# A change to a kernel

A Trainium2 kernel in raw Bass. Each change is traced through the code before it is run; then its result is given, and at the end why.

## The inputs

From the reference program:

~~~python
kernel_name = 'mk_hybrid_d1_jaxref_r8_a54e73'
~~~

The reference program's inputs, by name, type and shape:

~~~text
L0_attn_a_x: float32 [16, 512, 128]
L0_attn_a_Wq: float32 [128, 1024]
L0_attn_a_Wk: float32 [128, 1024]
L0_attn_a_Wv: float32 [128, 1024]
L0_attn_a_Wb: float32 [128, 8]
L0_attn_a_Wa: float32 [128, 8]
L0_attn_a_A_log: float32 [8]
L0_attn_a_dt_bias: float32 [8]
L0_attn_a_Wg: float32 [128, 1024]
L0_attn_a_o_norm_w: float32 [128]
L0_attn_a_Wo: float32 [1024, 128]
L0_attn_a_W_fc: float32 [128, 512]
L0_attn_a_W_proj: float32 [512, 128]
L0_attn_b_ln1_g: float32 [128]
L0_attn_b_ln1_b: float32 [128]
L0_attn_b_ln2_g: float32 [128]
L0_attn_b_ln2_b: float32 [128]
L0_attn_b_tm_mix_k: float32 [128]
L0_attn_b_tm_mix_v: float32 [128]
L0_attn_b_tm_mix_r: float32 [128]
L0_attn_b_time_decay: float32 [128]
L0_attn_b_time_first: float32 [128]
L0_attn_b_wk: float32 [128, 128]
L0_attn_b_wv: float32 [128, 128]
L0_attn_b_wr: float32 [128, 128]
L0_attn_b_wo: float32 [128, 128]
L0_attn_b_cm_mix_k: float32 [128]
L0_attn_b_cm_mix_r: float32 [128]
L0_attn_b_cwk: float32 [128, 512]
L0_attn_b_cwv: float32 [512, 128]
L0_attn_b_cwr: float32 [128, 128]
L0_ffn_Wg: float32 [128, 8]
L0_ffn_W1: float32 [8, 128, 512]
L0_ffn_b1: float32 [8, 512]
L0_ffn_W2: float32 [8, 512, 128]
L0_ffn_b2: float32 [8, 128]
~~~

## The kernel

This version passes the check below. Parts that the changes do not touch are left out, as marked.

~~~python
import numpy as np
import concourse.bass as bass
from concourse import mybir
from contextlib import ExitStack
F32 = mybir.dt.float32
I32 = mybir.dt.int32
BF16 = mybir.dt.bfloat16
ALU = mybir.AluOpType
ACT = mybir.ActivationFunctionType
AX = mybir.AxisListType
P = 128
B, S, D = 16, 512, 128
NT = B * S // P
TPB = S // P
H, DK = 8, 128
HG = 4
NG = H // HG
FF = 512
NF = FF // P
E = 8
# ... lines 21 to 27 left out
def bc(ap, n):
    return ap.unsqueeze(2).to_broadcast([ap.shape[0], ap.shape[1], n])
# ... lines 30 to 76 left out
def norm_phase(nc, M, tag, src, eps, eps2=None, rms=False, keep=None, affine=None, rows=None):
    with Space(nc, tag) as s:
# ... lines 79 to 85 left out
        shift = s.sb("shift", [P, NT])
# ... lines 87 to 111 left out
        def _(dve):
# ... lines 113 to 139 left out
            if eps2 is not None:
                link(nc.vector.tensor_tensor(s12[:, :], s1[:, :], s1[:, :], ALU.mult))
                link(nc.vector.tensor_tensor(shift[:, :], s12[:, :], var[:, :], ALU.mult))
                nc.vector.tensor_scalar(tmp[:, :], shift[:, :], eps2, None, ALU.add).then_inc(var_ready, 1)
# ... lines 144 to 155 left out
            dve.sem_inc(copied, 2)
# ... lines 157 to 173 left out
        def _(act):
# ... lines 175 to 178 left out
            for p in range(2):
                act.sem_inc(rows_out[p], 16)
# ... lines 181 to 191 left out
        def _(pe):
            pe.sem_inc(turned_ready, 2)
# ... lines 194 to 200 left out
def gdn_gates(nc, M, I, T, alpha_dram):
    Q = NT * H // P
    with Space(nc, "gg") as s:
# ... lines 204 to 225 left out
        def _(sp):
# ... lines 227 to 242 left out
            sp.dma_start(end_dram.rearrange("(a n) -> a n", a=1), T.g[P - 1:P, :, :].rearrange("p t h -> p (t h)")).then_inc(end_out, 16)
            sp.wait_ge(end_out, 16)
            sp.dma_start(T.end[:, :, :].rearrange("p t h -> p (t h)"), end_dram.partition_broadcast(P)).then_inc(end_out, 16)
# ... lines 246 to 265 left out
        def _(act):
# ... lines 267 to 270 left out
            nc.scalar.activation(small[:, :], small[:, :], ACT.Exp, scale=-1.0).then_inc(act_ready, 1)
# ... lines 272 to 277 left out
        def _(dve):
# ... lines 279 to 283 left out
            dve.sem_inc(z_copied, 2)
            for p in range(2):
                dve.sem_inc(z_out[p], 32)
# ... lines 287 to 311 left out
            nc.vector.tensor_copy(fl(T.beta), pt[0][:, :])
            nc.vector.tensor_copy(fl(T.g), pt[1][:, :]).then_inc(table_ready, 1)
def gdn_phase(nc, M, I):
    alpha_dram = nc.dram_tensor("alpha_dram", [NT * H, P], F32, kind="Internal").ap()
    with Space(nc, "gt") as tb:
        class T:
            beta = tb.sb("beta", [P, NT, H])
            g = tb.sb("g", [P, NT, H])
            end = tb.sb("end", [P, NT, H])
        gdn_gates(nc, M, I, T, alpha_dram)
        gdn_main(nc, M, I, T, alpha_dram)
def gdn_main(nc, M, I, T, alpha_dram):
    with Space(nc, "gd") as s:
        w_all = s.sb("w_all", [P, 4, H * DK])
        wo = s.sb("wo", [P, H, D])
        o_norm = s.sb("o_norm", [P, 1])
        mask_t = s.sb("mask_t", [P, 1, P], I32)
        four_ident = s.sb("four_ident", [P, HG, P])
        eps_o = s.sb("eps_o", [P, 1])
        eps_1 = s.sb("eps_1", [P, 1])
# ... lines 332 to 339 stand in the diff
        inv = split(inv_all)
        neg_lt_all, inv_t_all = ([whole(f"{n}{par}") for par in range(2)] for n in ("neg_lt", "inv_t"))
        neg_lt, inv_t = ([split(t) for t in pair] for pair in (neg_lt_all, inv_t_all))
        BLOCKS, SQ = H * NB, BASE * BASE
        LINKS = 2 * (BASE // 2 - 1) + 5
        base_a = s.sb("base_a", [BLOCKS, SQ])
        base_w = s.sb("base_w", [BLOCKS, 2, SQ])
        prod = s.sb("prod", [BLOCKS, 512])
        corner = s.sb("corner", [BLOCKS, 64])
        HEAD = NB * (BASE * P + BASE)
# ... lines 350 to 370 stand in the diff
        sequence = [use for use, _, _ in order]
        leveled = [use for use, which, _ in order if isinstance(which, float)]
        place, uses = {}, {f"{n}{i}": [] for n, count in (("W", 4), ("Y", 2), ("Z", 2)) for i in range(count)}
        for use, _, banks in order:
            for g in range(NG if use != "out" else 1):
                name = banks[0] + banks[1 + g]
                place[use, g] = name, len(uses[name])
                uses[name].append((use, g))
        bank = {n: s.ps(n) for n in uses}
# ... lines 380 to 386 stand in the diff
        corner_turned = [s.sem(f"corner_turned{g}") for g in range(NG)]
        loaded, prepared, alpha_in, wait_taken, copy_wait_taken, corner_wait_taken, scale_wait_taken = (
            s.sem(n) for n in ("loaded", "prepared", "alpha_in", "wait_taken", "copy_wait_taken", "corner_wait_taken", "scale_wait_taken"))
        (zeroed, neg_out, base_in, base_link, base_out, inv_in, inv_t_in) = (
            s.sem(n) for n in ("zeroed", "neg_out", "base_in", "base_link", "base_out", "inv_in", "inv_t_in"))
        sp_wait_taken = s.sem("sp_wait_taken")
        block = s.block()
        flat = lambda x: x[:, :, :].rearrange("p h n -> p (h n)")
        hs = lambda g: slice(g * HG, (g + 1) * HG)
# ... lines 396 to 401 left out
        def narrow(x, l):
            return x.rearrange("p (h a s) -> p h a s", h=HG, s=1 << l)
        def place_of(use, g):
            return bank[place[use, g][0]]
        def half(x, l, which):
            return x.rearrange("p h (a two s) -> p h a two s", two=2, s=1 << l)[:, :, :, which, :]
        def shift(b, c, n):
            c += n
            return (b - 1, c + TPB) if c < 0 else (b + 1, c - TPB) if c >= TPB else (b, c)
        def past(use, g, b, c):
            b, c = shift(b, c, -role[use])
            name, at = place[use, g]
            return len(uses[name]) * (TPB * b + c + 1) + at
        def bank_of(use, g):
            return place[use, g][0]
        def wait_full(eng, use, g, b, c):
            eng.wait_ge(filled[bank_of(use, g)], past(use, g, b, c) + 1)
        def wait_drained(eng, use, g, b, c):
            eng.wait_ge(drained[bank_of(use, g)], past(use, g, b, c) + 1)
        def wait_free(eng, use, g, b, c):
            n = past(use, g, b, c)
# ... lines 423 to 429 stand in the diff
                eng.wait_ge(made[name], NG * (TPB * b + c) + g + 1)
        def per_token(table, b, c, g):
            return table[:, bass.ds(b * TPB + c, 1), hs(g)].rearrange("p a h -> p (a h)")
        def schedule(eng, step):
            def at(b, c, prev=True, cur=True, ahead=True):
                step(b, c, shift(b, c, -1) if prev else None, cur, shift(b, c, 1) if ahead else None)
            at(-1, TPB - 1, prev=False, cur=False)
            at(0, 0, prev=False)
            with eng.Fori(0, (B - 1) // ROUND) as i:
                for n in range(ROUND):
                    for c in range(1, TPB + 1):
                        at(*shift(ROUND * i + n, c, 0))
            for c in range(1, TPB):
                at(B - 1, c, ahead=c + 1 < TPB)
            at(B, 0, cur=False, ahead=False)
        @block.sync
        def _(sp):
# ... lines 447 to 451 left out
            row = lambda t: alpha_dram[bass.ds(t * H, H), :].rearrange("h n -> (h n)").partition_broadcast(P)
            sp.dma_start(alpha[:, :], row(0)).then_inc(alpha_in, 16)
            sp.wait_ge(prepared, 3)
            for n in range(2):
                for g in range(NG):
                    sp.dma_start(by_token(inv_dram[n], hs(g)), y_s[g][:, :, :]).then_inc(zeroed, 16)
            sp.wait_ge(zeroed, 64)
            diagonal = lambda t: bass.AP(t.tensor, t.offset, [[BASE * P + BASE, BLOCKS], [P, BASE], [1, BASE]])
            def next_alpha(b, c):
                t = TPB * b + c
                wait_made(sp, "scanned", b, c, NG - 1)
                sp.sem_inc(sp_wait_taken, 1)
                if not (isinstance(t, int) and t + 1 == NT):
                    sp.dma_start(alpha[:, :], row(t + 1)).then_inc(alpha_in, 16)
            def base_blocks(b, c):
                t = TPB * b + c
                for g in range(NG):
                    wait_drained(sp, "KK", g, b, c)
                    sp.dma_start(by_token(neg_dram, hs(g)), neg_lt[c % 2][g]).then_inc(neg_out, 16)
                sp.wait_ge(neg_out, 16 * NG * t + 16 * NG)
                sp.sem_inc(sp_wait_taken, 1)
# ... lines 473 to 478 left out
                sp.sem_inc(sp_wait_taken, 1)
                if not (isinstance(t, int) and t == 0):
                    for g in range(NG):
                        wait_full(sp, f"Y{LEVELS - 1}", g, *shift(b, c, -1))
                sp.dma_start(inv_all[:, :, :, :].rearrange("p g h n -> p (g h) n"), by_token(inv_dram[1], slice(0, H))).then_inc(inv_in, 16)
                for g in range(NG):
                    wait_full(sp, "E", g, *shift(b, c, -2))
# ... lines 486 to 488 left out
                sp.sem_inc(sp_wait_taken, 1)
            def step(b, c, prev, cur, ahead):
# ... lines 491 to 495 left out
        def _(pe):
            def fill(use, g, b, c, product):
                wait_free(pe, use, g, b, c)
                for h in range(HG):
                    last = product(bank[bank_of(use, g)][:, h * P:(h + 1) * P], h)
                last.then_inc(filled[bank_of(use, g)], 1)
# ... lines 502 to 505 left out
            def project(name, n, g, b, c):
                wait_free(pe, name, g, b, c)
                wait_made(pe, "ht_copied", b, c, NG - 1)
                nc.tensor.matmul(bank[bank_of(name, g)][:, :], ht[:, :], w_all[:, n, g * 512:(g + 1) * 512],
                                 start=True, stop=True).then_inc(filled[bank_of(name, g)], 1)
            def turn_k(g, b, c):
                wait_drained(pe, "k", g, b, c)
                fill("k_t", g, b, c, turn(k_s[c % 2][g]))
            def turn_q(g, b, c):
                wait_drained(pe, "q", g, b, c)
                fill("q_t", g, b, c, turn(q_s[g]))
            def keys_keys(g, b, c):
                wait_drained(pe, "k_t", g, b, c)
                fill("KK", g, b, c, mm(k_t[g], k_t[g]))
            def keys_queries(g, b, c):
                wait_drained(pe, "q_t", g, b, c)
                fill("KQ", g, b, c, mm(k_t[g], q_t[g]))
            def keys_state(g, b, c):
                wait_drained(pe, "dS", g, *shift(b, c, -1))
                fill("KS", g, b, c, mm(k_t[g], state[g]))
            def queries_state(g, b, c):
                fill("QS", g, b, c, mm(q_t[g], state[g]))
# ... lines 528 to 534 stand in the diff
            def probs_delta(g, b, c):
                wait_drained(pe, "E", g, b, c)
                fill("PD", g, b, c, mm(attn_t[c % 2][g], delta[g]))
            def state_step(g, b, c):
                wait_made(pe, "delta_decayed", b, c, g)
                fill("dS", g, b, c, mm(k_s[c % 2][g], delta_d[g]))
            def turn_o(g, b, c):
                wait_made(pe, "o_normed", b, c, g)
                fill("o_t", g, b, c, turn(o[c % 2][g]))
            def output(b, c):
                wait_free(pe, "out", 0, b, c)
                for g in range(NG):
                    wait_drained(pe, "o_t", g, b, c)
                    for h in range(HG):
                        last = nc.tensor.matmul(bank[bank_of("out", 0)][:, 0:D], o_t[g][:, h, :], wo[:, g * HG + h, :],
                                                start=(g + h == 0), stop=(g == NG - 1 and h == HG - 1))
                last.then_inc(filled[bank_of("out", 0)], 1)
            def skip(use, g, b, c):
                wait_free(pe, use, g, b, c)
                pe.sem_inc(filled[bank_of(use, g)], 1)
            run = {"E": error, "PD": probs_delta, "dS": state_step, "KS": keys_state, "QS": queries_state, "o_t": turn_o,
                   "k_t": turn_k, "q_t": turn_q, "KK": keys_keys, "KQ": keys_queries}
            for n, name in enumerate("qkvz"):
                run[name] = lambda g, b, c, name=name, n=n: project(name, n, g, b, c)
            def step(b, c, prev, cur, ahead):
                tiles = {PREV: prev, CUR: (b, c) if cur and c else None, AHEAD: ahead}
                def both(*names):
                    for use in names:
                        for g in range(NG):
                            one(use, g)
                def one(use, g):
# ... lines 566 to 568 left out
                    else:
                        skip(use, g, *shift(b, c, role[use]))
                def low(l, g):
# ... lines 572 to 578 left out
                    pe.sem_inc(corner_wait_taken, 1)
                    for h in range(HG):
                        out = place_of(f"Y{l}", g)[:, h * P:(h + 1) * P]
                        if l == LEVELS - 1:
                            last = nc.tensor.matmul(out[HALF:P, 0:HALF], neg_lt[c % 2][g][0:HALF, h, HALF:P], inv[g][0:HALF, h, 0:HALF],
# ... lines 584 to 589 left out
                    last.then_inc(filled[bank_of(f"Y{l}", g)], 1)
                def high(l, g):
# ... lines 592 to 595 left out
                    pe.sem_inc(corner_wait_taken, 1)
                    for h in range(HG):
                        out = place_of(f"Z{l}", g)[:, h * 64:(h + 1) * 64]
                        if l == LEVELS - 1:
                            last = nc.tensor.matmul(out[0:HALF, :], y_s[g][HALF:P, h, 0:HALF], inv_t[c % 2][g][HALF:P, h, HALF:P],
                                                    start=True, stop=True, tile_position=(HALF, 0))
                            continue
                        for at in CORNERS:
                            last = nc.tensor.matmul(place_of(f"Z{l}", g)[at, h * 32:(h + 1) * 32], y_s[g][at, h, 0:HALF],
                                                    half(inv_t[c % 2][g][at, h:h + 1, at], l, HIGH)[:, 0, :, :],
                                                    start=True, stop=True, tile_position=(at.start, at.start))
                    last.then_inc(filled[bank_of(f"Z{l}", g)], 1)
                merge = {"Y": low, "Z": high}
                for use in sequence:
                    if use in leveled:
                        for g in range(NG):
                            if cur:
# ... lines 613 to 615 left out
                    elif use != "out":
                        both(use)
                    elif prev:
                        output(*prev)
                    else:
                        skip("out", 0, *shift(b, c, PREV))
# ... lines 622 to 624 left out
        def passed(eng, use, g, b, c):
            wait_full(eng, use, g, b, c)
            eng.sem_inc(drained[bank_of(use, g)], 1)
        @block.scalar
        def _(act):
            def step(b, c, prev, cur, ahead):
                def copy_out(use, tile, dest, func=ACT.Copy, only=None):
                    for g in range(NG) if only is None else (only,):
                        if tile:
                            wait_full(act, use, g, *tile)
                            nc.scalar.activation(flat(dest[g]), bank[bank_of(use, g)][:, :], func).then_inc(drained[bank_of(use, g)], 1)
                        else:
                            passed(act, use, g, *shift(b, c, role[use]))
                par, other = c % 2, (c + 1) % 2
                def level(l):
                    for g in range(NG):
                        if not cur:
                            passed(act, f"Y{l}", g, b, c)
                            continue
                        wait_full(act, f"Y{l}", g, b, c)
                        y = place_of(f"Y{l}", g)
                        if l == LEVELS - 1:
                            last = nc.scalar.activation(y_s[g][HALF:P, :, 0:HALF], y[HALF:P, :].rearrange("p (h n) -> p h n", n=P)[:, :, 0:HALF], ACT.Copy)
# ... lines 648 to 664 stand in the diff
                    o_now = o[prev[1] % 2][g]
                    for h in range(HG):
                        last = nc.scalar.activation(o_now[:, h, :], o_now[:, h, :], ACT.Copy, scale=o_unit[:, g, h:h + 1])
                    last.then_inc(made["o_normed"], 1)
                def squares(x, scratch, into):
                    for h in range(HG):
                        last = nc.scalar.activation(scratch[:, h, :], x[:, h, :], ACT.Square, accum_out=into[:, h:h + 1])
                    return last
                def key_squares(g):
                    if ahead:
                        wait_drained(act, "k", g, *ahead)
                        squares(k_s[other][g], sq_k[g], sum_k[:, g, :]).then_inc(made["k_sums"], 1)
                copy_out("q", ahead, q_s, ACT.Silu)
                if ahead:
                    if not (isinstance(b, int) and b < 0):
                        wait_full(act, "out", 0, *shift(b, c, -2))
                    for g in range(NG):
                        wait_drained(act, "q", g, *ahead)
                        squares(q_s[g], sq_q[g], sum_q[ahead[1]][:, g, :]).then_inc(made["q_sums"], 1)
                copy_out("v", ahead, v_s[other], ACT.Silu)
                for g in range(NG):
                    if prev:
                        wait_drained(act, "PD", g, *prev)
                        if g:
                            wait_made(act, "o_sums", *prev, g - 1)
                        squares(o[prev[1] % 2][g], sq_o, o_sum[:, g, :]).then_inc(made["o_sums"], 1)
                if prev:
                    for g in range(NG):
                        wait_full(act, "dS", g, *prev)
# ... lines 694 to 702 stand in the diff
                                         ACT.Sqrt, bias=eps_1[:, :]).then_inc(made["k_roots"], NG)
                if prev:
# ... lines 705 to 719 stand in the diff
        @block.gpsimd
        def _(pool):
            tt = nc.gpsimd.tensor_tensor
            def stage(b, c, cur):
                if cur:
# ... lines 725 to 737 stand in the diff
            def step(b, c, prev, cur, ahead):
                if ahead:
                    stage(*ahead, (b, c) if cur else None)
                if prev:
                    for g in range(NG):
                        decay_delta(g, *prev)
                for g in range(NG):
                    if prev:
                        pc = prev[1]
                        wait_made(pool, "o_sums", *prev, g)
# ... lines 748 to 759 stand in the diff
                        tt(state[g][:, :, :], state[g][:, :, :], bc(per_token(T.end, b, c, g), P), ALU.mult).then_inc(made["state_decayed"], 1)
            for h in range(HG):
                nc.gpsimd.tensor_copy(four_ident[:, h, :], M.ident[:, :])
            nc.gpsimd.memset(base_w[:, :, :], 0.0).then_inc(prepared, 1)
            for g in range(NG):
                last = nc.gpsimd.memset(flat(y_s[g]), 0.0)
            last.then_inc(prepared, 1)
            pool.wait_ge(prepared, 3)
            schedule(pool, step)
        @block.vector
        def _(dve):
            tt = nc.vector.tensor_tensor
            view = lambda use, g: bank[bank_of(use, g)][:, :].rearrange("p (h n) -> p h n", n=P)
            def take(use, g, b, c, dest, make):
                wait_full(dve, use, g, b, c)
                make(dest[:, :, :], view(use, g)).then_inc(drained[bank_of(use, g)], 1)
            def scan(g, b, c):
# ... lines 777 to 782 stand in the diff
                all_heads = lambda x: x[:, :, :].rearrange("p g h -> p (g h)")
                here = lambda x: x[:, bass.ds(b * TPB + c, 1), :].rearrange("p a h -> p (a h)")
                wait_made(dve, "k_sums", b, c, NG - 1)
                nc.vector.tensor_scalar(all_heads(per_square), all_heads(sum_k), 1e-6, None, ALU.add).then_inc(made["k_scale"], NG // 2)
# ... lines 787 to 797 stand in the diff
            def base_inverse(b, c, part):
                t = TPB * b + c
                links = [LINKS * t + (0 if part == 0 else BASE - 2)]
                def link(ins):
                    ins.then_inc(base_link, 1)
                    links[0] += 1
                    dve.wait_ge(base_link, links[0])
                at = lambda x, row, col, *dims: bass.AP(x.tensor, x.offset + BASE * row + col, [list(x.ap[0]), *map(list, dims)])
# ... lines 806 to 809 left out
                for row in range(BASE // 2 - 2, -1, -1) if part == 0 else ():
                    n = BASE // 2 - 1 - row
                    p = prod[:, 0:2 * n * n].rearrange("p (q t m) -> p q t m", q=2, t=n)
                    link(tt(p, at(a, row, row + 1, [two, 2], [0, n], [1, n]),
# ... lines 814 to 817 left out
                n = BASE // 2
                p = prod[:, :].rearrange("p (i j k) -> p i j k", i=n, j=n)
                link(tt(p, at(a, 0, n, [BASE, n], [0, n], [1, n]), at(w, n, n, [0, n], [1, n], [BASE, n]), ALU.mult))
                link(nc.vector.tensor_reduce(corner[:, :].rearrange("p (i j) -> p i j", i=n), p, AX.X, ALU.add))
                link(tt(p, at(w, 0, 0, [BASE, n], [0, n], [1, n]),
                        corner[:, :].rearrange("p (k j) -> p j k", k=n).unsqueeze(1).to_broadcast([BLOCKS, n, n, n]), ALU.mult))
                link(nc.vector.tensor_reduce(at(w, 0, n, [BASE, n], [1, n]), p, AX.X, ALU.add))
                turned = base_w[:, 1, :].rearrange("p (i j) -> p j i", i=BASE)
# ... lines 826 to 836 stand in the diff
                    wait_drained(dve, "QS", g, b, c)
                    take("PD", g, b, c, here, lambda out, x: tt(out, x, out, ALU.add))
                else:
                    take("PD", g, b, c, here, lambda out, x: nc.vector.tensor_copy(out, x))
            def state_next(g, b, c):
                if c:
                    wait_made(dve, "state_decayed", b, c, g)
                    take("dS", g, b, c, state[g], lambda out, x: tt(out, x, out, ALU.add))
                else:
                    take("dS", g, b, c, state[g], lambda out, x: nc.vector.tensor_copy(out, x))
            def o_variance(g, b, c):
                wait_made(dve, "o_sums", b, c, g)
                wait_made(dve, "q_sums", b, c, g)
                nc.vector.scalar_tensor_tensor(o_var[:, g, :], sum_q[c][:, g, :], float(DK) * DK * 1e-6, o_sum[:, g, :],
                                               ALU.mult, ALU.add).then_inc(made["o_vars"], 1)
            def unit_o(g, b, c):
                wait_made(dve, "o_roots", b, c, g)
                nc.vector.reciprocal(o_unit[:, g, :], o_root[:, g, :]).then_inc(made["o_units"], 1)
            def step(b, c, prev, cur, ahead):
                tiles = {PREV: prev, CUR: (b, c) if cur and c else None, AHEAD: ahead}
                def both(task, which, use=None):
                    for g in range(NG):
                        if tiles[which]:
                            task(g, *tiles[which])
                        elif use:
                            passed(dve, use, g, *shift(b, c, which))
                def level(l, g):
                    if not cur:
                        passed(dve, f"Z{l}", g, b, c)
                        return
                    z = place_of(f"Z{l}", g)
                    turned = inv_t[c % 2][g]
                    wait_full(dve, f"Z{l}", g, b, c)
                    if l == FIRST:
                        for at in CORNERS:
                            dve.sem_inc(wait_taken, 1)
                            m = half(mask_t[at, 0:1, at], l, HIGH).to_broadcast([HALF, HG, 32 >> l, 1 << l])
                            last = nc.vector.copy_predicated(half(turned[at, :, at], l, HIGH), m, narrow(z[at, 0:HG * 32], l))
                    elif l == FIRST + 1:
                        for at in QUARTERS:
                            last = nc.vector.tensor_copy(turned[at, :, at.start + 32:at.stop + 32], z[at, 0:HG * 32].rearrange("p (h n) -> p h n", h=HG))
                    else:
                        last = nc.vector.tensor_copy(turned[0:HALF, :, HALF:P], z[0:HALF, 0:256].rearrange("p (h n) -> p h n", h=HG))
                    last.then_inc(drained[bank_of(f"Z{l}", g)], 1)
                    if l == FIRST:
                        wait_drained(dve, f"Z{l}", g, b, c)
                        nc.vector.transpose(flat(inv[g]), flat(turned)).then_inc(squares_turned[g], 1)
                    elif l == FIRST + 1:
                        wait_drained(dve, f"Z{l}", g, b, c)
                        nc.vector.transpose(inv[g][32:HALF, :, 0:32], turned[0:32, :, 32:HALF]).then_inc(corner_turned[g], 1)
                def add_out():
                    if prev:
                        pb, pc = prev
                        wait_full(dve, "out", 0, pb, pc)
                        x1 = M.X1[:, bass.ds(pb * TPB + pc, 1), :].rearrange("p a d -> p (a d)")
                        tt(x1, bank[bank_of("out", 0)][:, 0:D], x1, ALU.add).then_inc(drained[bank_of("out", 0)], 1)
                    else:
                        passed(dve, "out", 0, *shift(b, c, PREV))
                both(delta_out, PREV, "E")
                if ahead:
# ... lines 897 to 917 stand in the diff
                if ahead:
                    base_inverse(*ahead, 1)
            dve.wait_ge(loaded, 16 * 7)
            nc.vector.memset(eps_o[:, :], float(DK) * 1e-12)
            nc.vector.memset(eps_1[:, :], 1e-6)
            dve.wait_ge(prepared, 2)
            for n in range(2):
                nc.vector.memset(bass.AP(base_w, n * SQ, [[2 * SQ, BLOCKS], [BASE + 1, BASE]]), 1.0)
# ... lines 926 to 928 left out
def ffn_phase(nc, M, I, tag, w_in, w_out):
    with Space(nc, tag) as s:
# ... lines 931 to 946 left out
        def _(pe):
            pe.wait_ge(w_loaded, 32)
            def lift(b, p):
                for f in range(NF):
                    pe.wait_ge(relu_ready, NF * b + f + 1)
                    nc.tensor.matmul(up[f][:, :], win[:, f * P:(f + 1) * P], M.HT[:, bass.ds(b, 1), 1:1 + S].rearrange("p a n -> p (a n)"),
# ... lines 953 to 963 left out
        def _(act):
            act.sem_inc(relu_ready, NF)
# ... lines 966 to 971 left out
        def _(dve):
            dve.sem_inc(res_ready, 1)
            dve.sem_inc(hid_ready, 1)
            dve.sem_inc(x_ready, 1)
# ... lines 976 to 988 left out
NQ = 4
SLOTS = CAP // P
PARTS = 5
def moe_phase(nc, M, I, tag, rows, acc, back=None):
    with Space(nc, tag) as g:
# ... lines 994 to 1004 left out
        with Space(nc, tag + "r") as s:
# ... lines 1006 to 1029 left out
            count = s.sb("count", [P, 1])
# ... lines 1031 to 1045 left out
            def _(sp):
# ... lines 1047 to 1050 left out
                with sp.Fori(0, B // 2) as i:
                    for p in range(2):
                        sp.wait_ge(lg_copied, 2 * i + p + 3)
                        sp.dma_start(logit_dram[:, bass.ds((2 * i + p) * S, S)], logits[p][:, :]).then_inc(logit_out[p], 16)
# ... lines 1055 to 1076 left out
            def _(act):
# ... lines 1078 to 1080 left out
                nc.scalar.activation(expo[:, :], rank[:, :], ACT.Exp, scale=-1.0).then_inc(expo_ready, 1)
            @block.tensor
            def _(pe):
# ... lines 1084 to 1089 left out
                with pe.Fori(0, BITS + 1) as i:
                    pe.wait_ge(counted, i + 1)
                    nc.tensor.matmul(tot[:, 0:1], group_ones[:, :], count[:, :], start=True, stop=True).then_inc(totalled, 1)
                pe.wait_ge(tie_ready, 1)
                nc.tensor.matmul(tot[:, 1:2], before_ones[:, :], count[:, :], start=True, stop=True).then_inc(before_ready, 1)
# ... lines 1095 to 1107 left out
            def _(dve):
# ... lines 1109 to 1113 left out
                dve.sem_inc(lg_copied, 2)
                for p in range(2):
                    dve.sem_inc(logit_out[p], 16)
# ... lines 1117 to 1131 left out
                for i in range(BITS):
                    nc.vector.tensor_scalar(above[:, :], score[:, :], trial[:, :].bitcast(F32), 0.0, ALU.is_ge, ALU.add,
                                            accum_out=count[:, :]).then_inc(counted, 1)
# ... lines 1135 to 1143 left out
                    dve.sem_inc(mask_taken, 1)
                    link(nc.vector.copy_predicated(trial[:, :], enough[:, :], kept_next[:, :]))
                nc.vector.tensor_scalar(above[:, :], score[:, :], trial[:, :].bitcast(F32), 0.0, ALU.is_gt, ALU.add,
                                        accum_out=count[:, :]).then_inc(counted, 1)
                dve.wait_ge(totalled, BITS + 1)
                nc.vector.tensor_scalar(equal[:, :], score[:, :], trial[:, :].bitcast(F32), 0.0, ALU.is_equal, ALU.add,
                                        accum_out=count[:, :]).then_inc(tie_ready, 1)
# ... lines 1151 to 1168 left out
                nc.vector.tensor_tensor(part_f[2][:, :], rest[:, :], part_f[1][:, :], ALU.subtract).then_inc(part_ready, 1)
# ... lines 1170 to 1184 left out
        with Space(nc, tag + "x") as s:
# ... lines 1186 to 1196 left out
            made = [s.sb(f"made{p}", [P, NQ, D]) for p in range(2 * NQ)]
# ... lines 1198 to 1209 left out
            def _(pool):
# ... lines 1211 to 1238 left out
                pool.wait_ge(scattered, 16 * SLOTS * E)
                if back is not None:
                    pool.sem_inc(returned, 1)
            if back is not None:
                @block.sync
                def _(sp):
                    sp.wait_ge(scattered, 16 * SLOTS * E)
# ... lines 1246 to 1296 left out
            def _(act):
                act.sem_inc(x_ready, 1)
                act.sem_inc(hid_ready, NF)
                for n in range(STEPS):
# ... lines 1301 to 1304 left out
                    nc.scalar.activation(x_t[n % 2][:, :], turn[:, :], ACT.Copy).then_inc(x_ready, 1)
# ... lines 1306 to 1311 left out
            def _(dve):
                tt = nc.vector.tensor_tensor
# ... lines 1314 to 1318 left out
                dve.sem_inc(list_copied, 1)
# ... lines 1320 to 1373 left out
def rwkv_mix_phase(nc, M, I, V):
    with Space(nc, "tm") as s:
# ... lines 1376 to 1380 left out
        decay = s.sb("decay", [P, 1])
# ... lines 1382 to 1409 left out
        def _(pe):
# ... lines 1411 to 1426 left out
            pe.sem_inc(att_ready, 2)
# ... lines 1428 to 1431 left out
        def _(act):
            nc.scalar.activation(decay[:, :], V("time_decay"), ACT.Exp).then_inc(decay_exp, 1)
            for freed in (k_ready, v_ready, r_ready):
                act.sem_inc(freed, 1)
            def take(b, p):
                act.wait_ge(fa_ready, b + 1)
                act.wait_ge(kvr_ready, 3 * b + 1)
                nc.scalar.activation(ks[p][:, :], kvr[0][:, :], ACT.Copy).then_inc(k_ready, 1)
                act.wait_ge(kvr_ready, 3 * b + 2)
                nc.scalar.activation(vs[p][:, :], kvr[1][:, :], ACT.Copy).then_inc(v_ready, 1)
                act.wait_ge(kvr_ready, 3 * b + 3)
                nc.scalar.activation(rs[p][:, :], kvr[2][:, :], ACT.Exp, scale=-1.0).then_inc(r_ready, 1)
# ... lines 1444 to 1452 left out
        def _(pool):
            def arguments(b, p):
                pool.wait_ge(top_ready, b + 1)
                nc.gpsimd.tensor_tensor(p_keep[p][:, :], peak[p][:, 0:S], top[p][:, :], ALU.subtract)
                nc.gpsimd.tensor_tensor(p_new[p][:, :], ks[p][:, :], top[p][:, :], ALU.subtract).then_inc(args2_ready, 1)
# ... lines 1458 to 1466 left out
            pool.sem_inc(y_ready, 2)
            in_pairs(pool, arguments, with_v)
        @block.vector
        def _(dve):
# ... lines 1471 to 1477 left out
            nc.vector.tensor_scalar(V("w"), decay[:, :], -1.0, None, ALU.mult).then_inc(chain, 1)
# ... lines 1479 to 1487 left out
            dve.sem_inc(fa_ready, 2)
            dve.sem_inc(added, 1)
            def maxima(b, p):
# ... lines 1491 to 1496 left out
                nc.vector.tensor_tensor(a_new[p][:, :], k[:, :], peak[p][:, 1:], ALU.subtract).then_inc(args_ready, 1)
# ... lines 1498 to 1534 left out
def rwkv_channel_phase(nc, M, I, V):
    with Space(nc, "cm") as s:
# ... lines 1537 to 1558 left out
        def _(pe):
            pe.wait_ge(loaded, 48)
            pe.sem_inc(r_ready, 1)
# ... lines 1562 to 1581 left out
        def _(pool):
            with pool.Fori(0, B) as b:
                pool.wait_ge(mixed_ready, 2 * b + 1)
                nc.gpsimd.tensor_tensor(change[:, :], M.HT[:, bass.ds(b, 1), 1:1 + S].rearrange("p a n -> p (a n)"),
                                        M.HT[:, bass.ds(b, 1), 0:S].rearrange("p a n -> p (a n)"), ALU.subtract).then_inc(change_ready, 1)
        @block.scalar
        def _(act):
            act.sem_inc(relu_ready, NF)
            act.sem_inc(rr_ready, 1)
# ... lines 1591 to 1600 left out
        def _(dve):
            for count, n in ((mixed_ready, 1), (hid_ready, 1), (chain, 1), (added, 2)):
                dve.sem_inc(count, n)
# ... lines 1604 to 1673 left out
    for level in range(LEVELS):
# ... lines 1675 to 1711 left out
~~~

## The check

Each version is built for the chip and then run in the instruction-level simulator with its race detector on. The run must end, and the outputs must be finite and agree with the reference within bounds. A version can fail by a data race, a semaphore race, a deadlock, NaN or inf, wrong values, a read of memory that it has not written, or a refusal by the build. The simulator fills memory that was never written with NaN and refuses most reads of bytes that still belong to an earlier tile.

## Change 1, to the kernel above

~~~diff
--- before.py
+++ after.py
@@ -332,8 +332,8 @@
         ht = s.sb("ht", [P, P])
         alpha = s.sb("alpha", [P, H * P])
         group = lambda name: [s.sb(f"{name}{g}", [P, HG, P]) for g in range(NG)]
-        (q_s, q_t, k_t, decay, decay_b, y_s, state, rhs, delta_d, o_t) = (group(n) for n in (
-            "q_s", "q_t", "k_t", "decay", "decay_b", "y_s", "state", "rhs", "delta_d", "o_t"))
+        (q_s, q_t, k_t, decay, delta, y_s, state, rhs, delta_d, o_t) = (group(n) for n in (
+            "q_s", "q_t", "k_t", "decay", "delta", "y_s", "state", "rhs", "delta_d", "o_t"))
         whole = lambda name: s.sb(name, [P, NG, HG, P])
         split = lambda t: [t[:, g, :, :] for g in range(NG)]
         inv_all = whole("inv")
@@ -350,21 +350,20 @@
         neg_dram = nc.dram_tensor("neg_dram", [H, HEAD], F32, kind="Internal").ap()
         inv_dram = nc.dram_tensor("inv_dram", [2, H, HEAD], F32, kind="Internal").ap()
         by_token = lambda t, heads: t[heads, 0:P * P].rearrange("h (p n) -> p h n", n=P)
-        delta = decay_b
         k_s, z_s, v_s, attn_t, o = ([group(f"{n}{par}_") for par in range(2)] for n in (
             "k_s", "z_s", "v_s", "attn_t", "o"))
         end_decay = [s.sb(f"end_decay{par}", [P, NG, HG]) for par in range(2)]
         sq_q, sq_k, sq_o = o_t, delta_d, s.sb("sq_o", [P, HG, P])
         table = lambda name: s.sb(name, [P, NG, HG])
-        sum_q, beta_k = ([table(f"{n}{i}") for i in range(count)] for n, count in (("sum_q", TPB), ("beta_k", 2)))
-        sum_k, root_k, per_square, minus_beta_k, o_sum, o_var, o_root, o_unit = (table(n) for n in (
-            "sum_k", "root_k", "per_square", "minus_beta_k", "o_sum", "o_var", "o_root", "o_unit"))
+        sum_q, minus_beta_k = ([table(f"{n}{i}") for i in range(count)] for n, count in (("sum_q", TPB), ("minus_beta_k", 2)))
+        sum_k, root_k, minus_root_k, per_square, o_sum, o_var, o_root, o_unit = (table(n) for n in (
+            "sum_k", "root_k", "minus_root_k", "per_square", "o_sum", "o_var", "o_root", "o_unit"))
         LV = range(FIRST, LEVELS)
         PREV, CUR, AHEAD = -1, 0, 1
         LEVEL = 0.0
         order = [("q", AHEAD, "W01"), ("E", PREV, "W23"), ("v", AHEAD, "Y01"), ("PD", PREV, "Z01"), ("dS", PREV, "W01"),
-                 ("k", AHEAD, "Y01"), ("KS", CUR, "W23"), ("Y4", LEVEL, "Z01"), ("k_t", AHEAD, "W01"), ("KK", AHEAD, "Y01"),
-                 ("Z4", LEVEL, "Z01"), ("QS", CUR, "W01"), ("z", AHEAD, "W23"), ("q_t", AHEAD, "Y01"), ("Y5", LEVEL, "Z01"),
+                 ("k", AHEAD, "Y01"), ("KS", CUR, "W23"), ("k_t", AHEAD, "W01"), ("KK", AHEAD, "Y01"), ("Y4", LEVEL, "Z01"),
+                 ("QS", CUR, "W01"), ("Z4", LEVEL, "Z01"), ("z", AHEAD, "W23"), ("q_t", AHEAD, "Y01"), ("Y5", LEVEL, "Z01"),
                  ("KQ", AHEAD, "W23"), ("o_t", PREV, "Y01"), ("Z5", LEVEL, "Z01"), ("out", PREV, "Y01"), ("Y6", LEVEL, "W01"),
                  ("Z6", LEVEL, "W23")]
         role = {use: int(which) for use, which, _ in order}
@@ -380,7 +379,7 @@
         filled = {n: s.sem(f"filled_{n}") for n in uses}
         drained = {n: s.sem(f"drained_{n}") for n in uses}
         made = {n: s.sem(n) for n in ("ht_copied", "q_sums", "k_sums", "k_roots", "k_scale", "k_scaled", "v_scaled",
-                                      "state_decayed", "scanned", "decay_beta", "rhs_ready",
+                                      "state_decayed", "scanned", "end_kept", "minus_roots",
                                       "delta_decayed", "o_sums", "o_vars", "o_roots", "o_units",
                                       "o_gated", "o_normed")}
         squares_turned = [s.sem(f"squares_turned{g}") for g in range(NG)]
@@ -423,7 +422,7 @@
             if not (isinstance(n, int) and n == 0):
                 eng.wait_ge(drained[bank_of(use, g)], n)
         def wait_made(eng, name, b, c, g):
-            if name in ("rhs_ready", "state_decayed"):
+            if name == "state_decayed":
                 assert c > 0
                 eng.wait_ge(made[name], NG * (TPB - 1) * b + NG * (c - 1) + g + 1)
             else:
@@ -528,7 +527,7 @@
             def error(g, b, c):
                 wait_drained(pe, f"Z{LEVELS - 1}", g, b, c)
                 if c:
-                    wait_made(pe, "rhs_ready", b, c, g)
+                    wait_drained(pe, "KS", g, b, c)
                 else:
                     wait_made(pe, "v_scaled", b, c, g)
                 fill("E", g, b, c, mm(inv_t[c % 2][g], rhs[g] if c else v_s[c % 2][g]))
@@ -648,17 +647,16 @@
                         else:
                             last = nc.scalar.activation(half(y_s[g][:, :, 0:HALF], l, LOW), narrow(y[:, 0:HG * 32], l), ACT.Copy)
                         last.then_inc(drained[bank_of(f"Y{l}", g)], 1)
-                def by_decay(use, dest):
-                    for g in range(NG):
-                        if not (cur and c):
-                            passed(act, use, g, b, c)
-                            continue
-                        wait_full(act, use, g, b, c)
-                        act.sem_inc(scale_wait_taken, 1)
-                        for h in range(HG):
-                            last = nc.scalar.activation(dest[g][:, h, :], place_of(use, g)[:, h * P:(h + 1) * P], ACT.Copy,
-                                                        scale=T.g[:, bass.ds(b * TPB + c, 1), g * HG + h].rearrange("p a -> p a"))
-                        last.then_inc(drained[bank_of(use, g)], 1)
+                def by_decay(use, dest, g):
+                    if not (cur and c):
+                        passed(act, use, g, b, c)
+                        return
+                    wait_full(act, use, g, b, c)
+                    act.sem_inc(scale_wait_taken, 1)
+                    for h in range(HG):
+                        last = nc.scalar.activation(dest[g][:, h, :], place_of(use, g)[:, h * P:(h + 1) * P], ACT.Copy,
+                                                    scale=T.g[:, bass.ds(b * TPB + c, 1), g * HG + h].rearrange("p a -> p a"))
+                    last.then_inc(drained[bank_of(use, g)], 1)
                 def norm_o(g):
                     wait_made(act, "o_gated", *prev, g)
                     wait_made(act, "o_units", *prev, g)
@@ -694,9 +692,7 @@
                 for g in range(NG):
                     copy_out("k", ahead, k_s[other], ACT.Silu, g)
                     key_squares(g)
-                level(4)
                 copy_out("k_t", ahead, k_t)
-                by_decay("KS", rhs)
                 if ahead:
                     wait_made(act, "k_sums", *ahead, NG - 1)
                     nc.scalar.activation(root_k[:, :, :].rearrange("p g h -> p (g h)"), sum_k[:, :, :].rearrange("p g h -> p (g h)"),
@@ -705,15 +701,18 @@
                     wait_made(act, "o_vars", *prev, NG - 1)
                     nc.scalar.activation(o_root[:, :, :].rearrange("p g h -> p (g h)"), o_var[:, :, :].rearrange("p g h -> p (g h)"),
                                          ACT.Sqrt, bias=eps_o[:, :], scale=1.0 / DK).then_inc(made["o_roots"], NG)
+                level(4)
+                if prev:
                     for g in range(NG):
                         norm_o(g)
                 copy_out("z", ahead, z_s[other], ACT.Silu)
                 copy_out("q_t", ahead, q_t)
                 level(5)
-                by_decay("QS", o[par])
+                by_decay("QS", o[par], 0)
                 if ahead:
                     wait_made(act, "q_sums", *ahead, NG - 1)
                 copy_out("o_t", prev, o_t)
+                by_decay("QS", o[par], 1)
                 level(6)
             act.wait_ge(prepared, 3)
             schedule(act, step)
@@ -725,13 +724,11 @@
                     wait_full(pool, "z", NG - 1, *cur)
                 pool.sem_inc(copy_wait_taken, 1)
                 nc.gpsimd.tensor_copy(ht[:, :], M.HT[:, bass.ds(b, 1), c * P + 1:c * P + 1 + P].rearrange("p a n -> p (a n)")).then_inc(made["ht_copied"], NG)
-            def decays(b, c):
+            def keep_ends(b, c):
                 for g in range(NG):
                     wait_made(pool, "scanned", b, c, g)
-                    wait_made(pool, "k_scaled", b, c, g)
                     pool.sem_inc(copy_wait_taken, 1)
-                    nc.gpsimd.tensor_copy(end_decay[c % 2][:, g, :].unsqueeze(2), decay[g][:, :, P - 1:P])
-                    tt(decay_b[g][:, :, :], decay[g][:, :, :], bc(minus_beta_k[:, g, :], P), ALU.mult).then_inc(made["decay_beta"], 1)
+                    nc.gpsimd.tensor_copy(end_decay[c % 2][:, g, :].unsqueeze(2), decay[g][:, :, P - 1:P]).then_inc(made["end_kept"], 1)
             def decay_delta(g, b, c):
                 wait_drained(pool, "E", g, b, c)
                 tt(delta_d[g][:, :, :], delta[g][:, :, :], bc(end_decay[c % 2][:, g, :], P), ALU.mult).then_inc(made["delta_decayed"], 1)
@@ -748,12 +745,12 @@
                         wait_drained(pool, "z", g, *prev)
                         tt(o[pc % 2][g][:, :, :], z_s[pc % 2][g][:, :, :], o[pc % 2][g][:, :, :], ALU.mult).then_inc(made["o_gated"], 1)
                 if ahead:
-                    decays(*ahead)
+                    keep_ends(*ahead)
                     for g in range(NG):
-                        wait_made(pool, "k_roots", *ahead, g)
+                        wait_made(pool, "minus_roots", *ahead, g)
                         wait_drained(pool, "v", g, *ahead)
                         v = v_s[ahead[1] % 2][g]
-                        tt(v[:, :, :], v[:, :, :], bc(root_k[:, g, :], P), ALU.mult).then_inc(made["v_scaled"], 1)
+                        tt(v[:, :, :], v[:, :, :], bc(minus_root_k[:, g, :], P), ALU.mult).then_inc(made["v_scaled"], 1)
                 if cur and c:
                     for g in range(NG):
                         wait_full(pool, "QS", g, b, c)
@@ -777,6 +774,7 @@
                 dve.wait_ge(alpha_in, 16 * (b * TPB + c) + 16)
                 if not (isinstance(b, int) and b * TPB + c == 0):
                     wait_drained(dve, "KQ", g, *shift(b, c, -1))
+                    wait_made(dve, "end_kept", *shift(b, c, -1), g)
                 nc.vector.tensor_tensor_scan(flat(decay[g]), alpha[:, g * 512:(g + 1) * 512], flat(four_ident),
                                              0.0, ALU.mult, ALU.add).then_inc(made["scanned"], 1)
             def key_scale(b, c):
@@ -787,11 +785,20 @@
                 dve.wait_ge(made["k_scale"], NG * (b * TPB + c) + NG // 2)
                 nc.vector.reciprocal(all_heads(per_square), all_heads(per_square)).then_inc(made["k_scale"], NG - NG // 2)
                 wait_made(dve, "k_scale", b, c, NG - 1)
-                nc.vector.scalar_tensor_tensor(all_heads(minus_beta_k), here(T.beta), -1.0, all_heads(per_square), ALU.mult, ALU.mult)
-                tt(all_heads(beta_k[c % 2]), here(T.beta), all_heads(per_square), ALU.mult).then_inc(made["k_scaled"], NG)
+                nc.vector.scalar_tensor_tensor(all_heads(minus_beta_k[c % 2]), here(T.beta), -1.0, all_heads(per_square),
+                                               ALU.mult, ALU.mult).then_inc(made["k_scaled"], NG)
+            def negate_roots(b, c):
+                wait_made(dve, "k_roots", b, c, NG - 1)
+                nc.vector.tensor_scalar(minus_root_k[:, :, :].rearrange("p g h -> p (g h)"), root_k[:, :, :].rearrange("p g h -> p (g h)"),
+                                        -1.0, None, ALU.mult).then_inc(made["minus_roots"], NG)
             def mask_keys(g, b, c):
-                wait_made(dve, "decay_beta", b, c, g)
-                take("KK", g, b, c, neg_lt[c % 2][g], lambda out, x: tt(out, x, decay_b[g][:, :, :], ALU.mult))
+                wait_made(dve, "k_scaled", b, c, g)
+                wait_made(dve, "scanned", b, c, g)
+                wait_full(dve, "KK", g, b, c)
+                for h in range(HG):
+                    last = nc.vector.scalar_tensor_tensor(neg_lt[c % 2][g][:, h, :], view("KK", g)[:, h, :], minus_beta_k[c % 2][:, g, h:h + 1],
+                                                          decay[g][:, h, :], ALU.mult, ALU.mult)
+                last.then_inc(drained[bank_of("KK", g)], 1)
             def mask_queries(g, b, c):
                 wait_made(dve, "scanned", b, c, g)
                 take("KQ", g, b, c, attn_t[c % 2][g], lambda out, x: tt(out, x, decay[g][:, :, :], ALU.mult))
@@ -826,11 +833,16 @@
                 nc.vector.tensor_copy(turned, base_w[:, 0, :].rearrange("p (j i) -> p j i", j=BASE)).then_inc(base_link, 1)
                 assert links[0] - LINKS * t == LINKS - 1 if isinstance(t, int) else True
             def delta_out(g, b, c):
-                take("E", g, b, c, delta[g], lambda out, x: tt(out, x, bc(beta_k[c % 2][:, g, :], P), ALU.mult))
-            def rhs_whole(g, b, c):
-                wait_drained(dve, "KS", g, b, c)
+                take("E", g, b, c, delta[g], lambda out, x: tt(out, x, bc(minus_beta_k[c % 2][:, g, :], P), ALU.mult))
+            def minus_rhs(g, b, c):
                 wait_made(dve, "v_scaled", b, c, g)
-                tt(rhs[g][:, :, :], v_s[c % 2][g][:, :, :], rhs[g][:, :, :], ALU.subtract).then_inc(made["rhs_ready"], 1)
+                wait_full(dve, "KS", g, b, c)
+                dve.sem_inc(wait_taken, 1)
+                for h in range(HG):
+                    last = nc.vector.scalar_tensor_tensor(rhs[g][:, h, :], view("KS", g)[:, h, :],
+                                                          T.g[:, bass.ds(b * TPB + c, 1), g * HG + h].rearrange("p a -> p a"),
+                                                          v_s[c % 2][g][:, h, :], ALU.mult, ALU.add)
+                last.then_inc(drained[bank_of("KS", g)], 1)
             def o_whole(g, b, c):
                 here = o[c % 2][g]
                 if c:
@@ -897,21 +909,23 @@
                     scan(0, *ahead)
                 both(o_whole, PREV, "PD")
                 both(state_next, PREV, "dS")
+                both(o_variance, PREV)
                 if ahead:
                     scan(1, *ahead)
-                both(o_variance, PREV)
+                both(minus_rhs, CUR, "KS")
                 if ahead:
                     key_scale(*ahead)
                 both(mask_keys, AHEAD, "KK")
+                both(unit_o, PREV)
+                if ahead:
+                    negate_roots(*ahead)
                 level(4, 0)
-                both(unit_o, PREV)
                 level(4, 1)
-                both(rhs_whole, CUR)
                 if ahead:
                     base_inverse(*ahead, 0)
-                both(mask_queries, AHEAD, "KQ")
                 level(5, 0)
                 level(5, 1)
+                both(mask_queries, AHEAD, "KQ")
                 add_out()
                 level(6, 0)
                 level(6, 1)
~~~

### Trace

1. Hunks in order.
   - `decay_b` becomes `delta` as its own buffer, and the alias goes.
   - `beta_k` ×2 and `minus_beta_k` ×1 become `minus_beta_k` ×2 and `minus_root_k`.
   - `order`: Y4 moves behind k_t and KK, and Z4 behind QS.
   - `made`: `decay_beta` and `rhs_ready` go; `end_kept` and `minus_roots` come.
   - `error` waits on drained KS.
   - ACT: `by_decay` works per group and no longer takes KS. level(4) moves behind the roots. QS is split around o_t.
   - Pool: `decays` becomes `keep_ends`; v is scaled by `minus_root_k`.
   - DVE: scan waits `end_kept`. `negate_roots` and `minus_rhs` are new, `mask_keys` reads PSUM per head, and the step order changes.

2. Space. Ten groups stay ten. Small tables: two plus one before, two plus one after. Growth is zero.

3. Does the sign still come out? v becomes -root·v. `minus_rhs` gives KS·g + (-v) = -(v - g·KS). E = inv·rhs is negated, and `delta_out` multiplies by `minus_beta_k`, so delta is beta·inv·(v - g·KS). For c = 0, E uses `v_s` = -v alone and the same product restores the sign. `mask_keys` gives KK·(-beta·per_square)·decay, the same three factors as before. Values agree.

4. Bank order, by bank:
   - W01: q, dS, k_t, QS, Y6.
   - W23: E, KS, z, KQ, Z6.
   - Y01: v, k, KK, q_t, o_t, out.
   - Z01: PD, Y4, Z4, Y5, Z5.

   Each bank's sequence matches the old one, so `past` numbers do not move; only the PE interleaving does.

5. Can the new orders lock? PE runs q, E, v, PD, dS, k, KS, k_t, KK, Y4, QS, Z4, z, q_t, Y5, KQ, o_t, Z5, out, Y6, Z6.
   - QS needs k_t drained, which ACT does before level(4).
   - Z4 needs Y4 drained. ACT first needs `o_vars`, from DVE `o_variance`, which waits only on ACT sums.
   - DVE level 4 sits behind `minus_rhs` (KS, ahead of it on PE), `mask_keys` (KK, also ahead), `unit_o` (`o_roots`, ACT before level 4) and `negate_roots` (`k_roots`, likewise).
   - ACT `norm_o` needs `o_units` and the pool's `o_gated`; neither waits on a later ACT item.
   - o_t on PE needs `o_normed` and drained q_t; ACT does z, q_t and level 5 before QS 0 and o_t.
   - Y6 group 1 needs QS 1 drained, which follows the o_t copy, whose fill precedes Y6.
   - Z5 precedes `mask_queries` on DVE, and its fill does not need KQ drained; Z6 does, and comes later.
   - Pool's `v_scaled` waits `minus_roots`, and `negate_roots` waits on nothing later in that pool step.

   No cycle appears. Waits inside `low` and `high` are left out.

6. New counters. `end_kept`: pool increments once per g per tile, 2 per tile. scan(0,0) skips; scan at (0,1) g = 0 waits 2·0+0+1 = 1, g = 1 waits 2. At tile t it waits 2(t-1)+g+1, met by `keep_ends` one step back. `minus_roots` adds NG per tile in one instruction; pool waits 2t+g+1. Each has one incrementing engine. Drained KS comes from DVE both ways: `last.then_inc` for c > 0, `passed` for c = 0 and the ends.

7. Is `decay` overwritten while read? Readers are `keep_ends` (covered by `end_kept`), `mask_keys` (earlier on DVE than `mask_queries`, so covered with it) and `mask_queries` (drained KQ). The old cover through `decay_beta` is replaced.

8. Is the separate `delta` overwritten while PD or `decay_delta` reads it? Next step's `delta_out` waits E full. On PE that E follows PD and dS, and dS waited `delta_decayed`. The Trainium skill's TensorE page says matmuls start and complete in program order. Closed.

9. `minus_root_k`: could `negate_roots(0,1)` overwrite it while pool still scales v of (0,0)? There is no prev there, and `minus_rhs` is skipped at c = 0, so the obvious wait is absent. However, `negate_roots` follows `mask_keys(0,1)`, which waits KK. KK needs k of tile 1, and that projection waits `ht_copied` of tile 1, a pool instruction issued after v scaling of tile 0. Each pool core works its own partitions in order, so completion of the later copy on all cores covers the earlier multiply. Closed for every tile.

10. `root_k` is now read by DVE. ACT's next Sqrt could overtake only if nothing ties it to `negate_roots(t)`. The DVE step ends with Z6 drained, after `base_inverse` links that wait on later DVE completions. Next step's E, or its skip, needs W2 and W3 free, so PE reaches k only afterwards, and ACT's Sqrt follows its copy of k. Ordered, including step (0,0), where E is skipped.

11. `minus_beta_k[c % 2]`: ahead has prev's parity. `delta_out` for prev is first in the DVE step and `key_scale` follows, with semaphore waits between. Reads in `mask_keys` wait `k_scaled`, which the writing instruction increments.

12. `rhs`: written at step s, read by `error` at s+1 behind drained KS; the next `minus_rhs` follows `delta_out`, which waited that E full. `v_s`: written again for tile c+2 at step s+1, after PE fills v, which follows E, which waited KS drained. For c = 0, E itself reads `v_s` before v is filled.

13. Operand legality. `scalar_tensor_tensor` takes one PSUM tensor, one SBUF tensor and a [P,1] scalar. The Trainium skill's PSUM page limits VectorE to one PSUM tensor input and does not count pointer scalars, so both uses fit; outputs go to SBUF. The T.g scalar with a runtime tile index has the shape ACT used, and `dve.sem_inc(wait_taken, 1)` stands in front of it, as before `copy_predicated`. Whether register pressure on DVE is felt cannot be formed from the printed lines.

14. `k_t` and `q_t`: KS and QS of cur precede the ahead fills of k_t and q_t respectively, but k_t is copied by ACT before QS, which reads only `q_t` and `state`. `state_decayed` waits QS full, and `o_whole` waits drained QS for each group.

15. Weighing: no fault was met. The riskiest new access is the write of `minus_root_k` against the pool's read at c = 0, closed by `wait_made(pe, "ht_copied", b, c, NG - 1)`. A residual risk lies in left-out waits and the register-held DVE scalar. The forecast is a pass.

Verdict before the run: it passes the check (chance of passing: 85 in 100).

### Result

The version failed with a data race.

~~~text
RaceCondition: Single-core race (core 0)
WRITE(gd_end_decay0) without proper synchronization with prior op READ(gd_end_decay0) which is Pool instruction #24, but this WRITE is only synchronized with Pool instructions through #23.
Prior Instruction I-4885 :  PL TensorTensor wait:S[gd_drained_W2]>=R[Pool_tmp_4882] out=[dt.float32@gd_delta_d0_set:[[512, 128], [1, 512]]] in=[dt.float32@gd_delta0_set:[[512, 128], [1, 512]], dt.float32@gd_end_decay0_set:[[8, 128], [1, 4], [0, 128]]] op=AluOpType.mult  update:S[gd_delta_decayed]++1
Current Instruction I-4916 :  PL TensorCopy out=[dt.float32@gd_end_decay0_set:[[8, 128], [1, 4]]] in=[dt.float32@gd_decay0_set+127:[[512, 128], [128, 4]]]  update:S[gd_end_kept]++1
~~~

## Trying a fix

The pool's copy I-4916 writes `end_decay0`, group 0, while its own earlier multiply I-4885, Pool instruction #24 and the one that raises `delta_decayed`, may still read it. The current side is covered only through #23. `step` runs `decay_delta` for `prev` and then `keep_ends` for `ahead`, two tiles later, so `c % 2` picks the same buffer. Removing `wait_made(pool, "k_scaled", b, c, g)` set this off: `key_scale` follows `state_next`, which waits for dS, and dS waits for `delta_decayed`. The wait left, `scanned` for group 0, comes from `scan(0, *ahead)`, ahead of `state_next`, and covers no such read. Group 1 is scanned after `state_next`. A repair must tie the copies to completion of both `prev` multiplies. Waiting on `delta_decayed` names that dependence directly, without bringing back the beta-scale dependence the change removed.

~~~diff
--- before.py
+++ after.py
@@ -725,5 +725,7 @@
                 pool.sem_inc(copy_wait_taken, 1)
                 nc.gpsimd.tensor_copy(ht[:, :], M.HT[:, bass.ds(b, 1), c * P + 1:c * P + 1 + P].rearrange("p a n -> p (a n)")).then_inc(made["ht_copied"], NG)
-            def keep_ends(b, c):
+            def keep_ends(b, c, prev):
+                if prev:
+                    wait_made(pool, "delta_decayed", *prev, NG - 1)
                 for g in range(NG):
                     wait_made(pool, "scanned", b, c, g)
@@ -746,5 +748,5 @@
                         tt(o[pc % 2][g][:, :, :], z_s[pc % 2][g][:, :, :], o[pc % 2][g][:, :, :], ALU.mult).then_inc(made["o_gated"], 1)
                 if ahead:
-                    keep_ends(*ahead)
+                    keep_ends(*ahead, prev)
                     for g in range(NG):
                         wait_made(pool, "minus_roots", *ahead, g)
~~~

`delta_decayed` rises `NG` times per tile, and the wait for `prev` at `NG - 1` counts both multiplies, already issued in this step, so it cannot lock. The first two steps have no `prev` and no earlier reader. No space or count changes. The `copy_wait_taken` increment still follows two waits, as in the old code. The other reused buffers traced have later waits, but left-out lines and a second race hidden behind this one remain the risk. Chance of passing: 80 in 100.

The patched version passed the check.

The run confirms that one wait in `keep_ends` removes the reported race; it was not run on a chip. The fault is cured, with slightly more order than needed: the group 0 copy also waits for the group 1 multiply. "Both `prev` multiplies" is too much for a repair to need, since `scan(1, *ahead)` already covered group 1. "Still follows two waits" holds for group 0 only, and only in a step with a `prev`.

## Why change 1 failed

The rule is the checker's: a write must be synchronized with an earlier read of the same bytes, even when both are instructions of the Pool queue. Before the change, `wait_made(pool, "k_scaled", b, c, g)` in `decays` gave that order for both groups, through `key_scale`, `state_next` and dS.

On a chip (not run) only the checker should object: both operands start at partition 0, and the Trainium skill's GPSIMD page has each core finish its share of one instruction before starting the next.

The trace in hindsight. No step visited the write-after-read on `end_decay`. Step 7 came nearest: "The old cover through `decay_beta` is replaced." It checked `decay` only. The waits deleted with `decays` were not listed, so the loss of the pool's `k_scaled` wait went unseen, though `mask_keys` gaining a wait on the same semaphore, on DVE, was in view.

The printed code showed it: `c % 2` on `prev` and `ahead`, and `decay_delta` before `keep_ends` in one Pool step. The intervening `o_sums` wait depends on PD drained, which PE fills before dS, so it gives no cover.

Step 9 leaned on each Pool core working in order. That holds for the same cores on a chip, but the message shows that the checker does not accept bare Pool program order. Its closing still stands through the `ht_copied` increment of a later Pool instruction, and the patched version, which leaves those lines alone, raised nothing there. Step 10 says that the DVE step ends with Z6 drained, but `base_inverse(*ahead, 1)` comes after it; the order that the step needs is not affected. Step 15's finding of no fault and its forecast of a pass were false.

To carry over. When a rewrite drops a semaphore wait because its named data is no longer read, trace what else that wait ordered, including the reuse of a two-slot buffer by the same Pool queue; do so per group, since here group 1 stayed covered and group 0 did not.
